# A change to a kernel

A Trainium2 kernel in raw Bass. Each change is traced through the code before it is run; then its result is given, and at the end why.

## The inputs

From the reference program:

~~~python
kernel_name = 'mk_seq_preln_d1_jaxref_r4_5c19c4'
~~~

The reference program's inputs, by name, type and shape:

~~~text
L0_attn_x: float32 [16, 512, 512]
L0_attn_Wq: float32 [256, 512]
L0_attn_Wk: float32 [256, 512]
L0_attn_Wv: float32 [512, 512]
L0_attn_Wog: float32 [512, 512]
L0_attn_Wig: float32 [8, 512]
L0_attn_big: float32 [8]
L0_attn_Wfg: float32 [8, 512]
L0_attn_bfg: float32 [8]
L0_attn_gamma: float32 [8, 64]
L0_attn_Wout: float32 [512, 512]
L0_ffn_w1: float32 [2048, 512]
L0_ffn_b1: float32 [2048]
L0_ffn_w2: float32 [512, 2048]
L0_ffn_b2: float32 [512]
~~~

## The kernel

This version passes the check below. Parts that the changes do not touch are left out, as marked.

~~~python
from contextlib import ExitStack
import concourse.bass as bass
from concourse import mybir
F32 = mybir.dt.float32
F16 = mybir.dt.float16
I32 = mybir.dt.int32
ALU = mybir.AluOpType
ACT = mybir.ActivationFunctionType
AX = mybir.AxisListType
RMAX = bass.bass_isa.ReduceOp.max
RADD = bass.bass_isa.ReduceOp.add
P = 128
# ... lines 13 to 19 left out
HI, LO = 0, 1
# ... lines 21 to 31 left out
def block_program(nc, x, Wq, Wk, Wv, Wog, Wig, big, Wfg, bfg, gamma, Wout, w1, b1, w2, b2, out):
    B, S, D = x.shape
    QK, DV_ALL = Wq.shape[0], Wv.shape[0]
    NH, DHV = gamma.shape
    DQ = QK // NH
    FF = w1.shape[0]
    T = S // P
    KD = D // P
    NF = FF // P
    HG = NH * DQ // P
    H4 = NH // HG
    VA = DHV + 1
    GATE_F = 32
# ... lines 45 to 50 stand in the diff
    assert (T, KD, HG, QK, DV_ALL) == (4, 4, 2, 256, D)
    HEADS = [g * H4 + h for h in range(H4) for g in range(HG)]
    U_GATE, U_V, U_K, U_Q, U_KTOK, U_O = 0, 1, 5, 7, 9, 12
    U_HT, U_Y, U_X = (16, 17, 18, 22), (19, 23, 26, 27), (20, 21, 24, 25)
# ... lines 55 to 61 left out
    with ExitStack() as ctx:
        def sb(name, shape, dt=F32):
            return ctx.enter_context(nc.sbuf_tensor(name, shape, dt))
        def pb(name):
            return ctx.enter_context(nc.psum_tensor(name, [P, 2, 512], F32))
        def sem(name):
            return ctx.enter_context(nc.semaphore(name))
        wT = sb("wT", [P, 2, KD, 4 * D], F16)
        wgT = sb("wgT", [P, 2, KD, GROWS], F16)
        w1T = sb("w1T", [P, KD, FF], F16)
        w2T = sb("w2T", [P, NF, D], F16)
        b1c = sb("b1c", [P, NF])
        b2r = sb("b2r", [P, D])
        gate_bias = sb("gate_bias", [GROWS, 1])
        ident = sb("ident", [P, P])
        ident16 = sb("ident16", [P, P], F16)
# ... lines 78 to 81 left out
        amax = sb("amax", [P, 6])
        pow2 = sb("pow2", [P, 6])
        wscale = sb("wscale", [P, 6])
# ... lines 85 to 91 stand in the diff
        x1b = sb("x1b", [P, T, D])
        xT = sb("xT", [P, 2, KD, S], F16)
        hoT = sb("hoT", [P, 2, KD, S], F16)
        x2T = sb("x2T", [P, 2, KD, S], F16)
# ... lines 96 to 104 left out
        g32 = sb("g32", [P, 2, S])
        gT = sb("gT", [P, 2, NF, S], F16)
# ... lines 107 to 112 left out
        gu, gl = g32[0:NH, 0, :], g32[0:NH, 1, :]
# ... lines 114 to 118 left out
        kq_parts = (cst[:, :, :, :].rearrange("p a g n -> p (a g n)")[:, 0:HG * S].bitcast(F16)
                    .rearrange("p (a g s) -> p a g s", a=2, g=HG))
        kst = hoT[:, :, :, :].rearrange("p a k s -> p (a k) s")
        def qst(b):
            return xres[:, :, :].bitcast(F16).rearrange("p t (a s) -> p (t a) s", s=S) if isinstance(b, int) and b == 0 \
                else gT[:, HI, NF - NH:NF, :]
        rows = gT[:, :, :, :].bitcast(F32).rearrange("p a n s -> p (a n s)").rearrange("p (n s) -> p n s", s=D)
# ... lines 126 to 132 stand in the diff
        s_dchain = sem("s_dchain")
        s_amax = sem("s_amax")
        s_allmax = sem("s_allmax")
        s_scales = sem("s_scales")
# ... lines 137 to 144 stand in the diff
        x_loaded, res_loaded = sem("x_loaded"), sem("res_loaded")
        r_stored, w_stored = sem("r_stored"), sem("w_stored")
        r_loaded = [sem(f"r_loaded{g}") for g in range(HG)]
# ... lines 148 to 151 left out
        pf_free = [sem("pf_free0"), sem("pf_free1")]
# ... lines 153 to 160 left out
        gate_dve, gate_act = sem("gate_dve"), sem("gate_act")
# ... lines 162 to 174 left out
        def skipped(b, use):
            return sum(u < use for u in U_X) if isinstance(b, int) and b == B - 1 else 0
# ... lines 177 to 179 left out
            return at(b, PA_USES // 2, (KD + use - skipped(b, use)) // 2)
        def pa_done(b, use):
            return at(b, PA_USES // 2, (KD + use - skipped(b, use)) // 2 + 1)
# ... lines 183 to 189 stand in the diff
            return slice(t * P, (t + 1) * P)
        def per_head(ap, n):
            return ap.rearrange("p (a h) -> p a h", h=H4).unsqueeze(3).to_broadcast([P, HG, H4, n])
        def heads(j):
            return ph[:, :, 0:H4 * VA].rearrange("p a (h v) -> p a h v", v=VA)[:, :, :, 0:DHV]
        def by_head(ap):
            return ap.rearrange("p (a h v) -> p a h v", a=HG, h=H4)
# ... lines 197 to 202 stand in the diff
            sp.dma_start(xin[:, :, :], x[0].rearrange("(t p) d -> p t d", p=P)).then_inc(x_loaded, 16)
            for g, parts in enumerate(((Wq, Wk), (Wv,), (Wog,), (Wout,))):
                n = 4 * g
                for w in parts:
                    k = w.shape[0] // P
                    sp.dma_start(rows[:, n:n + k, :], w.rearrange("(n p) d -> p n d", p=P)).then_inc(s_wload[g], 16)
                    n += k
                if g == 0:
# ... lines 211 to 215 left out
                    sp.dma_start(g32[:, 0, :], gamma.rearrange("h v -> (h v)").partition_broadcast(P)).then_inc(s_small, 16)
# ... lines 217 to 219 left out
            def stage_a(b):
                if isinstance(b, int) and b == 0:
# ... lines 222 to 225 left out
            def gate_rows(b):
                sp.wait_ge(r_ok, at(b, 1, 1))
                sp.dma_start(gate_r[b], th[0:NH, :]).then_inc(r_stored, 16)
                sp.wait_ge(gate_act, at(b, 5, 4))
# ... lines 230 to 245 left out
            def store(fb):
                for t in range(T):
                    use = U_F2 + t
                    sp.wait_ge(pf_free[use % 2], pf_done(fb, use))
                    sp.dma_start(out[fb, tok(t), :], x1b[:, t, :]).then_inc(out_stored[t], 16)
            next_x(0)
            gate_rows(0)
# ... lines 253 to 259 stand in the diff
                gate_rows(b)
                stage_a(b)
# ... lines 262 to 269 left out
        def _(pool):
# ... lines 271 to 281 left out
            nc.gpsimd.affine_select(out=ident[:, :], in_=ident[:, :], compare_op=ALU.not_equal, fill=1.0,
                                    base=0, pattern=[[-1, P]], channel_multiplier=1)
            nc.gpsimd.affine_select(out=causal[:, :], in_=causal[:, :], compare_op=ALU.is_ge, fill=MASKED,
                                    base=0, pattern=[[1, P]], channel_multiplier=-1)
            nc.gpsimd.affine_select(out=own_head[:, :], in_=own_head[:, :], compare_op=ALU.is_ge, fill=0.0,
                                    base=0, pattern=[[-DQ, H4]], channel_multiplier=1).then_inc(s_pchain, 1)
            pool.wait_ge(s_pchain, 2)
            nc.gpsimd.affine_select(out=own_head[:, :], in_=own_head[:, :], compare_op=ALU.is_ge, fill=0.0,
                                    base=DQ - 1, pattern=[[DQ, H4]], channel_multiplier=-1)
            nc.gpsimd.tensor_copy(ident16[:, :], ident[:, :]).then_inc(s_ident, 1)
            def w_sum(n):
                pool.wait_ge(s_asum, n + 1)
                nc.gpsimd.partition_all_reduce(thr[:, 1:2], thr[:, 0:1], P, RADD).then_inc(s_allsum, 1)
# ... lines 295 to 300 stand in the diff
                        pool.wait_ge(r_loaded[n // 2], at(b, 16, 16))
                    rows_of = dec[:, 2 * n:2 * n + 2, :].rearrange("p h (t s) -> p (h t) s", s=P)
# ... lines 303 to 308 stand in the diff
                nc.gpsimd.tensor_tensor(qw[:, :, :], qw[:, :, :], qT[:, :, P:S], ALU.mult).then_inc(qw_ok, 1)
            def head_norm(b, j):
# ... lines 311 to 314 left out
                nc.gpsimd.tensor_tensor(hc, hc, per_head(hinv[:, :], DHV), ALU.mult).then_inc(hn_ok, 1)
            def gated_lo(b, j):
                pool.wait_ge(ho_hi, at(b, T, j + 1))
                nc.gpsimd.tensor_tensor(hoT[:, LO, :, tok(j)], hog[j % 2].rearrange("p (k s) -> p k s", s=P),
                                        hoT[:, HI, :, tok(j)], ALU.subtract).then_inc(ho_lo, 1)
            def residual_bias(b, t):
                use = U_Y[t]
                pool.wait_ge(pa_free[use % 2], pa_done(b, use))
                if not (isinstance(b, int) and b == 0):
                    pool.wait_ge(out_stored[t], at(b, 16, 0))
                nc.gpsimd.tensor_tensor(x1b[:, t, :], xres[:, t, :], b2r[:, :], ALU.add).then_inc(x1b_ok, 1)
# ... lines 326 to 329 left out
            pool.wait_ge(s_amax, 1)
            nc.gpsimd.partition_all_reduce(pow2[:, :], amax[:, :], P, RMAX).then_inc(s_allmax, 1)
# ... lines 332 to 352 stand in the diff
            sequence(0, True)
            with pool.Fori(1, B - 1) as b:
# ... lines 355 to 357 left out
        def _(act):
            def weights_hi():
                act.wait_ge(s_scales, 1)
                for n in range(W_BANKS):
                    g, k = divmod(n, KD)
                    act.wait_ge(s_wfill, n + 1)
                    if g < 4:
                        nc.scalar.activation(wT[:, HI, k, g * D:(g + 1) * D], wbank[n % 4], ACT.Copy,
                                             scale=wscale[:, g:g + 1]).then_inc(s_whi, 1)
                    else:
                        nc.scalar.activation(wgT[:, HI, :, :], wbank[n % 4][:, 0:KD * GROWS].rearrange("p (k r) -> p k r", r=GROWS),
                                             ACT.Copy, scale=wscale[:, W_GATE:W_GATE + 1]).then_inc(s_whi, 1)
            def load_w1():
                for n in range(4):
# ... lines 372 to 389 stand in the diff
                    act.wait_ge(pa_fill, pa_filled(when, use))
                    nc.scalar.activation(xT[:, HI, k, :], pa[:, use % 2, :], ACT.Copy,
                                         scale=X_SCALE).then_inc(x_hi, 1)
            def gates(b):
# ... lines 394 to 397 left out
                nc.scalar.activation(ge, ge, ACT.Exp).then_inc(gate_act, 1)
                value(b, 0)
                act.wait_ge(gate_dve, at(b, 4, 2))
                nc.scalar.activation(gl, gu, ACT.Ln).then_inc(gate_act, 1)
# ... lines 402 to 404 left out
                nc.scalar.activation(stack[32:32 + NH, :], gu, ACT.Exp, scale=-1.0).then_inc(gate_act, 1)
                act.wait_ge(gate_dve, at(b, 4, 4))
                nc.scalar.activation(ge[:, 0:LATE], ge[:, 0:LATE], ACT.Exp).then_inc(gate_act, 1)
                nc.scalar.activation(stack[64:64 + NH, 0:LATE], gf[:, 0:LATE], ACT.Exp).then_inc(gate_act, 1)
                value(b, 3)
            def value(b, t):
                use = U_V + t
                act.wait_ge(pa_fill, pa_filled(b, use))
                nc.scalar.activation(vaug[:, t, :, 0:DHV], pa[:, use % 2, :].rearrange("p (h v) -> p h v", v=DHV),
                                     ACT.Copy, scale=evac[:, W_V:W_V + 1]).then_inc(pa_free[use % 2], 1)
# ... lines 415 to 424 left out
            def gate_columns(b):
                act.wait_ge(ph_fill, at(b, PH_USES, U_GT + 1))
                nc.scalar.activation(gtok[:, :, :, :], ph[:, 0, :].rearrange("p (t a h) -> p t a h", t=T, h=32)[:, :, 0:3, 0:NH],
                                     ACT.Copy).then_inc(ph_free, 1)
# ... lines 429 to 442 left out
            def decay(b, first):
                act.wait_ge(masked, at(b, NH // 2, first // 2 + 1))
                if first == 0:
                    act.wait_ge(ph_free, at(b, PH_USES, U_GT + 1))
                for h in (first, first + 1):
                    for j in range(T):
                        last = nc.scalar.activation(dec[:, h, tok(j)], dec[:, h, tok(j)], ACT.Exp,
                                                    bias=gtok[:, j, ROW_C, h:h + 1])
                    last.then_inc(d_ok, 1)
# ... lines 452 to 456 left out
            def gelu(fb, f):
# ... lines 458 to 461 left out
                if f == 0:
                    act.wait_ge(gate_act, at(fb, 5, 5))
                nc.scalar.activation(g32[:, f % 2, :], pf[:, use % 2, :], ACT.Gelu, bias=b1c[:, f:f + 1],
                                     scale=1.0 / X_SCALE).then_inc(pf_free[use % 2], 1)
                act.wait_ge(pf_free[use % 2], pf_done(fb, use))
                nc.scalar.activation(gT[:, HI, f, :], g32[:, f % 2, :], ACT.Copy,
# ... lines 468 to 471 left out
            def gated_hi(b, j):
                use = U_HT[j]
                act.wait_ge(pa_free[use % 2], pa_done(b, use))
                nc.scalar.activation(hoT[:, HI, :, tok(j)], hog[j % 2].rearrange("p (k s) -> p k s", s=P),
                                     ACT.Copy).then_inc(ho_hi, 1)
            def sequence(b, fb, ahead):
                gates(b)
# ... lines 479 to 508 stand in the diff
            sequence(0, None, True)
            with act.Fori(1, B - 1) as b:
# ... lines 511 to 517 left out
        def _(dve):
            def largest(g):
                dve.wait_ge(s_wload[g], 32 if g == W_QK else 16)
                if g == W_OUT:
                    dve.wait_ge(s_small, 80)
                    wo = rows[:, 4 * g:4 * g + 4, :]
                    nc.vector.tensor_tensor(wo, wo, g32[:, 0, :].unsqueeze(1).to_broadcast([P, 4, D]),
                                            ALU.mult).then_inc(s_dchain, 1)
                    dve.wait_ge(s_dchain, 1)
                if g == W_QK:
                    dve.wait_ge(s_ident, 1)
                nc.vector.tensor_reduce(amax[:, g:g + 1], rows[:, 4 * g:4 * g + 4, :], AX.XY, ALU.max,
                                        apply_absolute_value=True)
            def scales():
# ... lines 532 to 534 left out
                nc.vector.tensor_reduce(amax[:, W_GELU:W_GELU + 1], b1c[:, :], AX.X, ALU.max,
                                        apply_absolute_value=True).then_inc(s_amax, 1)
                dve.wait_ge(s_allmax, 1)
                nc.vector.tensor_scalar(pow2[:, W_GELU:W_GELU + 1], pow2[:, W_GELU:W_GELU + 1], float(D), None,
                                        ALU.add).then_inc(s_dchain, 1)
                dve.wait_ge(s_dchain, 2)
                bits = pow2[:, :].bitcast(I32)
                nc.vector.tensor_scalar(bits, bits, 0x7F800000, None, ALU.bitwise_and).then_inc(s_dchain, 1)
                dve.wait_ge(s_dchain, 3)
                nc.vector.tensor_scalar(pow2[:, :], pow2[:, :], 2.0 ** -100, 1.0 / TOP, ALU.max, ALU.mult).then_inc(s_dchain, 1)
                dve.wait_ge(s_dchain, 4)
                nc.vector.reciprocal(wscale[:, :], pow2[:, :])
                nc.vector.tensor_copy(winv[:, :], pow2[:, :])
                nc.vector.tensor_scalar(split_scale[:, 1:2], pow2[:, W_QK:W_QK + 1], 2.0 ** 9, pow2[:, W_QK:W_QK + 1],
                                        ALU.mult, ALU.mult)
                for g, c in ((W_QK, 1.0 / X_SCALE), (W_V, 1.0 / X_SCALE), (W_O, 1.0 / X_SCALE), (W_OUT, 1.0 / H_SCALE),
                             (W_GATE, 1.0 / (X_SCALE * CAP))):
                    nc.vector.tensor_scalar(evac[:, g:g + 1], pow2[:, g:g + 1], c, None, ALU.mult)
                nc.vector.tensor_scalar(evac[:, W_GELU:W_GELU + 1], pow2[:, W_QK:W_QK + 1], DQ ** -0.5 / X_SCALE, None,
                                        ALU.mult).then_inc(s_scales, 1)
                dve.wait_ge(s_scales, 1)
                nc.vector.tensor_scalar(split_scale[:, 0:1], wscale[:, W_QK:W_QK + 1], 2.0 ** -9, None, ALU.mult)
                nc.vector.tensor_scalar(split_scale[:, 1:2], split_scale[:, 1:2], 2.0 ** 9, None,
                                        ALU.mult).then_inc(s_dchain, 1)
            def weights_lo():
                for n in range(W_BANKS):
                    g, k = divmod(n, KD)
                    dve.wait_ge(s_whi, n + 1)
                    if g < 4:
                        hi, lo = (wT[:, part, k, g * D:(g + 1) * D] for part in (HI, LO))
                        src = wbank[n % 4]
                    else:
                        hi, lo = (wgT[:, part, :, :] for part in (HI, LO))
# ... lines 568 to 594 stand in the diff
                nc.vector.tensor_tensor(dev[:, :], st[:, :, 2], st[:, :, 5], ALU.add).then_inc(order, 1)
                dve.wait_ge(order, ch.next())
                nc.vector.tensor_scalar(mean[:, :], mean[:, :], 0.5, None, ALU.mult)
                nc.vector.scalar_tensor_tensor(dif[:, :], dif[:, :], 0.25, dif[:, :], ALU.mult, ALU.mult)
                nc.vector.tensor_scalar(dev[:, :], dev[:, :], 1.0 / D, LN_EPS, ALU.mult, ALU.add).then_inc(order, 1)
                dve.wait_ge(order, ch.next())
            def norm_stats(b):
# ... lines 602 to 608 left out
                nc.vector.tensor_tensor(ve1[:, :], dif1[:, :], dev1[:, :], ALU.add).then_inc(var1, 1)
            def norm_apply(b):
                dve.wait_ge(rstd1_ok, at(b, 1, 1))
                for t in range(T):
                    nc.vector.tensor_scalar(xin[:, t, :], xin[:, t, :], mean1[:, t:t + 1], rstd1[:, t:t + 1],
                                            ALU.subtract, ALU.mult).then_inc(xn_ok, 1)
            def split_lo(b, ks):
                for k in ks:
                    when, use = x_use(b, k)
                    dve.wait_ge(x_hi, at(b, KD, k + 1))
                    nc.vector.scalar_tensor_tensor(xT[:, LO, k, :], pa[:, use % 2, :], X_SCALE, xT[:, HI, k, :],
                                                   ALU.mult, ALU.subtract).then_inc(pa_free[use % 2], 1)
            def gate_decay(b, ch, between):
                dve.wait_ge(pa_free[U_GATE % 2], pa_done(b, U_GATE))
                nc.vector.tensor_scalar(ge, th[GATE_F:GROWS, :], CAP, None, ALU.mult).then_inc(dve_a, 1)
                dve.wait_ge(dve_a, ch.next())
                nc.vector.scalar_tensor_tensor(ge, ge, -1.0, ge, ALU.mult, ALU.min).then_inc(gate_dve, 1)
# ... lines 626 to 628 left out
                dve.wait_ge(gate_act, at(b, 5, 1))
                nc.vector.tensor_scalar(gu, ge, 1.0, None, ALU.add).then_inc(gate_dve, 1)
                dve.wait_ge(gate_dve, at(b, 4, 2))
                nc.vector.scalar_tensor_tensor(ge, gu, 1.0, ge, ALU.subtract, ALU.subtract).then_inc(dve_a, 1)
                dve.wait_ge(dve_a, ch.next())
                nc.vector.tensor_tensor(gf, gf, ge, ALU.add).then_inc(dve_a, 1)
                dve.wait_ge(dve_a, ch.next())
                dve.wait_ge(gate_act, at(b, 5, 2))
                nc.vector.tensor_tensor(gf, gf, gl, ALU.subtract).then_inc(dve_a, 1)
                dve.wait_ge(dve_a, ch.next())
                nc.vector.tensor_tensor_scan(gu, gf, gi, 0.0, ALU.add, ALU.max).then_inc(gate_dve, 1)
# ... lines 640 to 644 left out
                nc.vector.tensor_tensor(th[0:NH, :], gl, gu, ALU.subtract).then_inc(r_ok, 1)
                nc.vector.tensor_tensor(stack[0:NH, :], gi, gl, ALU.subtract).then_inc(dve_a, 1)
# ... lines 647 to 652 left out
                nc.vector.tensor_tensor(gf[:, 0:LATE].rearrange("h (c s) -> h c s", s=P),
                                        stack[0:NH, 0:LATE].rearrange("h (c s) -> h c s", s=P),
                                        th[0:NH, P - 1:LATE:P].unsqueeze(2).to_broadcast(list(chunks)),
                                        ALU.add).then_inc(gate_dve, 1)
                between[1]()
            def split_parts(b, ch, use, whole):
                for n in range(HG):
                    dve.wait_ge(pa_free[(use + n) % 2], pa_done(b, use + n))
                nc.vector.tensor_scalar(kq_parts[:, HI, :, :], whole, split_scale[:, 0:1], None, ALU.mult).then_inc(dve_a, 1)
                dve.wait_ge(dve_a, ch.next())
                nc.vector.scalar_tensor_tensor(kq_parts[:, LO, :, :], whole, split_scale[:, 0:1], kq_parts[:, HI, :, :],
                                               ALU.mult, ALU.subtract).then_inc(dve_a, 1)
# ... lines 665 to 704 left out
            def head_stats(b, j, ch):
# ... lines 706 to 717 left out
                nc.vector.tensor_scalar(den[:, :], den[:, :], MLSTM_EPS, None, ALU.add).then_inc(dve_a, 1)
                dve.wait_ge(dve_a, ch.next())
                nc.vector.tensor_tensor(by_head(cent[j % 2]), heads(j), per_head(hsum[:, :], DHV),
                                        ALU.subtract).then_inc(ph_free, 1)
                nc.vector.scalar_tensor_tensor(den[:, :], den[:, :], MLSTM_EPS, den[:, :], ALU.mult, ALU.mult).then_inc(dve_a, 1)
                dve.wait_ge(dve_a, ch.next())
                dve.wait_ge(sq_ok, at(b, T, j + 1))
                nc.vector.tensor_reduce(hsum[:, :], square.rearrange("p a (h v) -> p (a h) v", v=DHV), AX.X,
                                        ALU.add).then_inc(dve_a, 1)
# ... lines 727 to 729 left out
                nc.vector.scalar_tensor_tensor(hvar[:, :], hsum[:, :], 1.0 / DHV, den[:, :], ALU.mult,
                                               ALU.add).then_inc(hvar_ok, 1)
            def gated(b, j):
# ... lines 733 to 739 left out
                nc.vector.scalar_tensor_tensor(hog[j % 2].rearrange("p (k s) -> p k s", s=P),
                                               pa[:, use % 2, :].rearrange("p (k s) -> p k s", s=P), H_SCALE,
                                               sigT[:, :, tok(j)], ALU.mult, ALU.mult).then_inc(pa_free[use % 2], 1)
            def residual(b, t, ch):
# ... lines 744 to 747 left out
                nc.vector.scalar_tensor_tensor(xres[:, t, :], pa[:, use % 2, :], evac[:, W_OUT:W_OUT + 1], xres[:, t, :],
                                               ALU.mult, ALU.add).then_inc(pa_free[use % 2], 1)
# ... lines 750 to 752 left out
                if t == T - 1:
                    mean_var(st2, mean2, dif2, dev2, dve_a, ch)
                    nc.vector.tensor_tensor(ve2[:, :], dif2[:, :], dev2[:, :], ALU.add).then_inc(var2, 1)
            def norm2_apply(fb, tiles):
                dve.wait_ge(rstd2_ok, at(fb, 1, 1))
                for t in tiles:
                    dve.wait_ge(x1b_ok, at(fb, T, t + 1))
                    nc.vector.tensor_scalar(xres[:, t, :], xres[:, t, :], mean2[:, t:t + 1], rstd2[:, t:t + 1],
                                            ALU.subtract, ALU.mult).then_inc(xn2_ok, 1)
            def split2_lo(fb, ks):
                for k in ks:
                    use = U_T2 + k
                    dve.wait_ge(x2_hi, at(fb, KD, k + 1))
                    nc.vector.scalar_tensor_tensor(x2T[:, LO, k, :], pf[:, use % 2, :], X_SCALE, x2T[:, HI, k, :],
                                                   ALU.mult, ALU.subtract).then_inc(pf_free[use % 2], 1)
            def gelu_lo(fb, f):
                dve.wait_ge(g_hi, at(fb, NF, f + 1))
                nc.vector.scalar_tensor_tensor(gT[:, LO, f, :], g32[:, f % 2, :], wscale[:, W_GELU:W_GELU + 1],
                                               gT[:, HI, f, :], ALU.mult, ALU.subtract).then_inc(gs_ok, 1)
            def result(fb, t):
# ... lines 773 to 775 left out
                nc.vector.scalar_tensor_tensor(x1b[:, t, :], pf[:, use % 2, :], winv[:, W_GELU:W_GELU + 1], x1b[:, t, :],
                                               ALU.mult, ALU.add).then_inc(pf_free[use % 2], 1)
            def sequence(b, fb, ahead):
                ca = Chain(b, DVE_A)
                run_f = fb is not None
                gate_decay(b, ca, [lambda: norm2_apply(fb, (0, 1)) if run_f else None,
                                   lambda: norm2_apply(fb, (2, 3)) if run_f else None])
# ... lines 783 to 786 left out
                for h in range(H4):
                    stack_heads(kst, (HI, HI, LO, LO), h, k_ok)
# ... lines 789 to 793 left out
                for h in range(H4):
                    if run_f and h % 2 == 0:
                        split2_lo(fb, (h, h + 1))
# ... lines 797 to 809 stand in the diff
                    state(b, j)
# ... lines 811 to 817 stand in the diff
                done(0)
                head_stats(b, 0, ca)
# ... lines 820 to 839 stand in the diff
            norm_apply(0)
            largest(W_QK)
# ... lines 842 to 848 left out
            with dve.Fori(1, B - 1) as b:
# ... lines 850 to 858 left out
        def _(pe):
            PARTS = ((HI, HI), (HI, LO), (LO, HI))
            def weights():
# ... lines 862 to 865 left out
                for n in range(W_BANKS):
                    g, k = divmod(n, KD)
                    bank = wbank[n % 4]
                    if n >= 4:
                        pe.wait_ge(s_wfree[n % 4], n // 4)
                    for i in range(4):
                        if g < 4:
                            last = nc.tensor.transpose(bank[:, tok(i)], rows[:, 4 * g + i, tok(k)], ident[:, :])
                        else:
                            last = nc.tensor.transpose(bank[:, i * GROWS:(i + 1) * GROWS], th[:, tok(i)],
                                                       ident[0:GROWS, 0:GROWS])
# ... lines 877 to 892 stand in the diff
                    pe.wait_ge(pa_free[use % 2], count)
                return pa[:, use % 2, :]
            def take_pf(fb, use):
                pe.wait_ge(pf_free[use % 2], at(fb, PF, PF_SETUP + use // 2))
                return pf[:, use % 2, :]
            def take_ph(b, use):
                if not (isinstance(b, int) and b == 0 and use == 0):
                    pe.wait_ge(ph_free, at(b, PH_USES, use))
            def transposes(b, ks):
                for k in ks:
                    bank = take_pa(*x_use(b, k))
                    for t in range(T):
                        if k == 0:
                            pe.wait_ge(xn_ok, at(b, T, t + 1))
                        last = nc.tensor.transpose(bank[:, tok(t)], xin[:, t, tok(k)], ident[:, :])
                    last.then_inc(pa_fill, 1)
            def gates(b):
                bank = take_pa(b, U_GATE)
# ... lines 911 to 917 left out
            def features(b, use, col):
                bank = take_pa(b, use)
# ... lines 920 to 924 left out
            def tokens(b, use, src, t, col):
                bank = take_pa(b, use)
# ... lines 927 to 931 left out
            def gate_columns(b):
                take_ph(b, U_GT)
                pe.wait_ge(gate_act, at(b, 5, 5))
# ... lines 935 to 938 left out
            def key_tokens(b):
                for n in range(HG):
                    pe.wait_ge(pa_free[(U_K + n) % 2], pa_done(b, U_K + n))
                for j in range(T - 1):
                    bank = take_pa(b, U_KTOK + j)
# ... lines 944 to 984 left out
            def head_transposes(b, j):
                bank = take_pa(b, U_HT[j])
# ... lines 987 to 993 left out
            def transposes2(fb, ks):
                for k in ks:
                    bank = take_pf(fb, U_T2 + k)
# ... lines 997 to 1001 left out
            def up(fb, f):
                bank = take_pf(fb, U_F1 + f)
                for k in range(KD):
                    if f == 0:
                        pe.wait_ge(pf_free[(U_T2 + k) % 2], pf_done(fb, U_T2 + k))
# ... lines 1007 to 1010 left out
            def down(fb, t, fs):
                bank = take_pf(fb, U_F2 + t) if fs[0] == 0 else pf[:, (U_F2 + t) % 2, :]
# ... lines 1013 to 1021 left out
            def sequence(b, fb, ahead):
                def hidden(*fs):
                    if fb is not None:
                        for f in fs:
                            up(fb, f)
                def model(t, fs):
                    if fb is not None:
# ... lines 1029 to 1036 left out
                    features(b, U_Q + n, C_QK + n * P)
                key_tokens(b)
                for n in range(KD):
# ... lines 1040 to 1058 stand in the diff
                chunk(b, 1)
                model(1, SECOND)
                head_transposes(b, 0)
# ... lines 1062 to 1080 stand in the diff
            sequence(0, None, True)
            with pe.Fori(1, B - 1) as b:
# ... lines 1083 to 1090 left out
_FFN = ["w1", "b1", "w2", "b2"]
# ... lines 1092 to 1105 left out
~~~

## The check

Each version is built for the chip and then run in the instruction-level simulator with its race detector on. The run must end, and the outputs must be finite and agree with the reference within bounds. A version can fail by a data race, a semaphore race, a deadlock, NaN or inf, wrong values, a read of memory that it has not written, or a refusal by the build. The simulator fills memory that was never written with NaN and refuses most reads of bytes that still belong to an earlier tile. The race detector takes semaphore waits and drains, with what follows from them, as order. Queue order serves between TensorE's matmuls and transposes, except in the row-tile case below; on another engine it does not order a compute instruction's write after an earlier compute instruction's read, whatever the distance. It also counts as data races, when nothing orders them, two engines on one PSUM bank and 32-partition quadrant, reads included; two matmuls from different row tiles of one tiling mode into one bank and quadrant; and two Pool instructions in which different Q7 cores both read or both write the same 16 partitions, the cores being counted from each operand's start partition. A wait on an engine's compute instruction covers its earlier compute instructions. Most reads of SBUF or PSUM bytes last written under another tensor's name are refused, padding included.

## Change 1, to the kernel above

~~~diff
--- before.py
+++ after.py
@@ -45,6 +45,7 @@
     GROWS = GATE_F + NH
     ROW_C, ROW_EM, ROW_G = range(3)
     STACK = 2 * 32 + NH
+    UNITS = FF * D // (P * D)
     LATE = S - P
     C_QK, C_V, C_O, C_OUT = 0, D, 2 * D, 3 * D
     W_QK, W_V, W_O, W_OUT, W_GATE, W_GELU = range(6)
@@ -85,7 +86,7 @@
         winv = sb("winv", [P, 6])
         split_scale = sb("split_scale", [P, 2])
         evac = sb("evac", [P, 6])
-        asum = sb("asum", [P, 16])
+        asum = sb("asum", [P, UNITS // 2])
         thr = sb("thr", [P, 4])
         xin = sb("xin", [P, T, D])
         xres = sb("xres", [P, T, D])
@@ -126,7 +127,7 @@
         pa, pf, ps, ph = pb("pa"), pb("pf"), pb("ps"), pb("ph")
         s_wload = [sem(f"s_wload{g}") for g in range(5)]
         s_small = sem("s_small")
-        s_w12 = [sem("s_w1load"), sem("s_w2load")]
+        s_w12 = [[sem(f"s_w{w}load{n}") for n in range(4)] for w in (1, 2)]
         s_const = sem("s_const")
         s_ident = sem("s_ident")
         s_pchain = sem("s_pchain")
@@ -137,8 +138,10 @@
         s_whi = sem("s_whi")
         s_wfill = sem("s_wfill")
         s_wfree = [sem(f"s_wfree{n}") for n in range(4)]
+        s_abs = sem("s_abs")
         s_asum = sem("s_asum")
         s_allsum = sem("s_allsum")
+        s_thr = sem("s_thr")
         s_low = sem("s_low")
         s_tern = sem("s_tern")
         s_ufill = sem("s_ufill")
@@ -183,7 +186,7 @@
         def x_use(b, k):
             return (b - 1, U_X[k]) if not (isinstance(b, int) and b == 0) else (-1, k + PA_USES - KD)
         PF = PF_USES // 2
-        PF_SETUP = 16
+        PF_SETUP = UNITS // 2
         def pf_done(fb, use):
             return at(fb, PF, PF_SETUP + use // 2 + 1)
         def tok(t):
@@ -197,6 +200,12 @@
         wbank = [pa[:, 0, :], pa[:, 1, :], ps[:, 0, :], ps[:, 1, :]]
         W_BANKS = 4 * KD + 1
         W_READ = [(W_BANKS - n + 3) // 4 for n in range(4)]
+        def tern(u):
+            return x2T[:, HI, u % 4, :]
+        def low(u):
+            return x2T[:, LO, u % 4, :]
+        def pair_bank(q):
+            return pf[:, q % 2, :].bitcast(F16).rearrange("p (u k c) -> p u k c", u=2, c=P)
         block = ctx.enter_context(nc.Block())
         @block.sync
         def _(sp):
@@ -253,7 +262,7 @@
             for n in range(4):
                 sp.wait_ge(s_tern, 4 * (n + 1))
                 sp.dma_start(rows[:, 4 * n:4 * n + 4, :],
-                             w2.rearrange("(n p) (c d) -> p n c d", p=P, d=D)[:, n, :, :]).then_inc(s_w12[1], 16)
+                             w2.rearrange("(n p) (c d) -> p n c d", p=P, d=D)[:, n, :, :]).then_inc(s_w12[1][n], 16)
             stage_a(0)
             with sp.Fori(1, B - 1) as b:
                 next_x(b)
@@ -295,6 +304,13 @@
             def layer_norm(b):
                 pool.wait_ge(var1, at(b, 1, 1))
                 nc.gpsimd.tensor_tensor(rstd1[:, :], ve1[:, :], half[:, 0:T], ALU.pow).then_inc(rstd1_ok, 1)
+            def ternary_low(w, units):
+                for u in units:
+                    if u == 0:
+                        pool.wait_ge(s_thr, w + 1)
+                    if UNITS * w + u >= 4:
+                        pool.wait_ge(s_tern, UNITS * w + u - 3)
+                    nc.gpsimd.tensor_scalar(low(u), rows[:, u, :], thr[:, 3:4], None, ALU.is_le).then_inc(s_low, 1)
             def decay(b):
                 for n in range(NH // 2):
                     if n % 2 == 0:
@@ -303,6 +319,7 @@
                     nc.gpsimd.tensor_tensor(rows_of, rows_of,
                                             causal[:, :].unsqueeze(1).to_broadcast([P, 2 * T, P]),
                                             ALU.add).then_inc(masked, 1)
+            def weigh_queries(b):
                 pool.wait_ge(fcol_ok, at(b, 1, 1))
                 pool.wait_ge(pa_free[(U_Q + 1) % 2], pa_done(b, U_Q + 1))
                 pool.wait_ge(pa_free[U_Q % 2], pa_done(b, U_Q))
@@ -332,21 +349,32 @@
             def sequence(b, ahead):
                 if ahead:
                     layer_norm(b + 1)
-                if isinstance(b, int) and b == 0:
+                first = isinstance(b, int) and b == 0
+                decay(b)
+                if first:
                     w_sum(0)
-                decay(b)
-                if isinstance(b, int) and b == 0:
+                    ternary_low(0, range(UNITS))
+                weigh_queries(b)
+                if first:
                     w_sum(1)
                 head_norm(b, 0)
                 head_norm(b, 1)
                 gated_lo(b, 0)
+                if first:
+                    ternary_low(1, range(0, 4))
                 head_norm(b, 2)
                 gated_lo(b, 1)
+                if first:
+                    ternary_low(1, range(4, 8))
                 head_norm(b, 3)
                 residual_bias(b, 0)
                 gated_lo(b, 2)
+                if first:
+                    ternary_low(1, range(8, 12))
                 residual_bias(b, 1)
                 gated_lo(b, 3)
+                if first:
+                    ternary_low(1, range(12, UNITS))
                 residual_bias(b, 2)
                 residual_bias(b, 3)
                 layer_norm2(b)
@@ -372,18 +400,29 @@
                     act.wait_ge(s_wfree[n], W_READ[n])
                 for n in range(4):
                     act.dma_start(rows[:, 4 * n:4 * n + 4, :],
-                                  w1.rearrange("(n p) d -> p n d", p=P)[:, 4 * n:4 * n + 4, :]).then_inc(s_w12[0], 16)
-            def ternary_out(w):
-                with act.Fori(0, 8) as i:
-                    for p in range(2):
-                        u = i * 2 + p
-                        act.wait_ge(s_ufill, i * 2 + (16 * w + p + 1))
-                        src = pf[:, p, 0:D // 2].bitcast(F16).rearrange("p (k c) -> p k c", c=P)
-                        if w == 0:
-                            dst = w1T[:, :, bass.ds(u * P, P)]
-                        else:
-                            dst = w2T[:, bass.ds((i * 2 + p) % 4 * 4, 4), bass.ds((i * 2 + p) // 4 * P, P)]
-                        nc.scalar.activation(dst, src, ACT.Copy).then_inc(pf_free[p], 1)
+                                  w1.rearrange("(n p) d -> p n d", p=P)[:, 4 * n:4 * n + 4, :]).then_inc(s_w12[0][n], 16)
+            def absolute_sums(w):
+                for n in range(UNITS // 2):
+                    if n % 2 == 0:
+                        act.wait_ge(s_w12[w][n // 2], 16)
+                    if w == 0 and n == 0:
+                        act.wait_ge(gate_act, 5)
+                    else:
+                        act.wait_ge(s_abs, UNITS // 2 * w + n)
+                    if w == 1 and n == 0:
+                        act.wait_ge(s_asum, 1)
+                    nc.scalar.activation(g32[:, :, :], rows[:, 2 * n:2 * n + 2, :], ACT.Abs,
+                                         accum_out=asum[:, n:n + 1]).then_inc(s_abs, 1)
+            def ternary_out(w, pairs):
+                for q in pairs:
+                    act.wait_ge(s_ufill, UNITS // 2 * w + q + 1)
+                    if w == 0:
+                        dst = w1T[:, :, 2 * q * P:(2 * q + 2) * P].rearrange("p k (u c) -> p u k c", c=P)
+                        src = pair_bank(q)
+                    else:
+                        dst = w2T[:, 8 * (q % 2):8 * (q % 2) + 8, q // 2 * P:(q // 2 + 1) * P]
+                        src = pair_bank(q).rearrange("p u k c -> p (u k) c")
+                    nc.scalar.activation(dst, src, ACT.Copy).then_inc(pf_free[q % 2], 1)
             def split_hi(b, ks):
                 for k in ks:
                     when, use = x_use(b, k)
@@ -479,30 +518,41 @@
                 keys(b)
                 gate_columns(b)
                 queries(b)
+                run_f = fb is not None
+                if not run_f:
+                    absolute_sums(0)
                 for n in range(KD):
                     decay(b, 2 * n)
                     output_gate(b, n)
-                    if fb is not None and n >= 2:
+                    if run_f and n >= 2:
                         split2_hi(fb, (2 * n - 4, 2 * n - 3))
-                if fb is not None:
+                if run_f:
                     for f in range(NF):
                         gelu(fb, f)
                 else:
-                    ternary_out(0)
-                    ternary_out(1)
+                    ternary_out(0, range(8))
+                    absolute_sums(1)
                 sigmoids(b)
                 squares(b, 0)
                 squares(b, 1)
                 gated_hi(b, 0)
+                if not run_f:
+                    ternary_out(1, (0, 1))
                 squares(b, 2)
                 gated_hi(b, 1)
                 squares(b, 3)
+                if not run_f:
+                    ternary_out(1, (2, 3))
                 gated_hi(b, 2)
                 if ahead:
                     split_hi(b + 1, (0, 1))
+                if not run_f:
+                    ternary_out(1, (4, 5))
                 gated_hi(b, 3)
                 if ahead:
                     split_hi(b + 1, (2, 3))
+                if not run_f:
+                    ternary_out(1, (6, 7))
             split_hi(0, range(KD))
             weights_hi()
             load_w1()
@@ -568,27 +618,20 @@
                         src = wbank[n % 4][:, 0:KD * GROWS].rearrange("p (k r) -> p k r", r=GROWS)
                     nc.vector.scalar_tensor_tensor(lo, src, wscale[:, g:g + 1], hi, ALU.mult,
                                                    ALU.subtract).then_inc(s_wfree[n % 4], 1)
-            def ternary(w):
-                dve.wait_ge(s_w12[w], 64)
-                base = 5 + 3 * w
-                nc.vector.tensor_reduce(asum[:, :], rows, AX.X, ALU.add, apply_absolute_value=True).then_inc(s_dchain, 1)
-                dve.wait_ge(s_dchain, base + 1)
+            def threshold(w):
+                dve.wait_ge(s_abs, UNITS // 2 * (w + 1))
                 nc.vector.tensor_reduce(thr[:, 0:1], asum[:, :], AX.X, ALU.add).then_inc(s_asum, 1)
                 dve.wait_ge(s_allsum, w + 1)
                 nc.vector.tensor_scalar(thr[:, 2:3], thr[:, 1:2], 1.0 / (FF * D), 0.7, ALU.mult, ALU.mult).then_inc(s_dchain, 1)
-                dve.wait_ge(s_dchain, base + 2)
-                nc.vector.tensor_scalar(thr[:, 3:4], thr[:, 2:3], -1.0, None, ALU.mult).then_inc(s_dchain, 1)
-                dve.wait_ge(s_dchain, base + 3)
-                with dve.Fori(0, 8) as i:
-                    for p in range(2):
-                        u = i * 2 + p
-                        unit = rows[:, bass.ds(u, 1), :].rearrange("p a d -> p (a d)")
-                        tern, low = x2T[:, HI, p, :], x2T[:, LO, p, :]
-                        nc.vector.tensor_scalar(low, unit, thr[:, 3:4], None, ALU.is_le).then_inc(s_low, 1)
-                        dve.wait_ge(s_low, i * 2 + (16 * w + p + 1))
-                        nc.vector.scalar_tensor_tensor(tern, unit, thr[:, 2:3], low, ALU.is_ge,
-                                                       ALU.subtract).then_inc(s_tern, 1)
-                    dve.wait_ge(s_ufill, i * 2 + (16 * w + 2))
+                dve.wait_ge(s_dchain, 6 + w)
+                nc.vector.tensor_scalar(thr[:, 3:4], thr[:, 2:3], -1.0, None, ALU.mult).then_inc(s_thr, 1)
+            def ternary(w, units):
+                for u in units:
+                    dve.wait_ge(s_low, UNITS * w + u + 1)
+                    if UNITS * w + u >= 4:
+                        dve.wait_ge(s_ufill, (UNITS * w + u) // 2 - 1)
+                    nc.vector.scalar_tensor_tensor(tern(u), rows[:, u, :], thr[:, 2:3], low(u), ALU.is_ge,
+                                                   ALU.subtract).then_inc(s_tern, 1)
             def mean_var(st, mean, dif, dev, order, ch):
                 nc.vector.tensor_tensor(mean[:, :], st[:, :, 1], st[:, :, 4], ALU.add)
                 nc.vector.tensor_tensor(dif[:, :], st[:, :, 1], st[:, :, 4], ALU.subtract)
@@ -797,13 +840,15 @@
                     stack_heads(qst(b), (HI, LO, HI, LO), h, kq_ok)
                 dve.wait_ge(kq_ok, at(b, H4, H4))
                 if not run_f:
-                    ternary(0)
+                    threshold(0)
                 def hidden(*fs):
                     if run_f:
                         for f in fs:
                             gelu_lo(fb, f)
                 hidden(0, 1)
                 for n in range(NH):
+                    if not run_f:
+                        ternary(0, (2 * n, 2 * n + 1))
                     weigh(b, n)
                     hidden(2 + n)
                 for j in range(T - 1):
@@ -811,7 +856,7 @@
                     hidden(NH + 2 + j)
                 hidden(13, 14, 15)
                 if not run_f:
-                    ternary(1)
+                    threshold(1)
                 def done(t):
                     if run_f:
                         result(fb, t)
@@ -820,20 +865,28 @@
                 head_stats(b, 1, ca)
                 gated(b, 0)
                 done(1)
+                if not run_f:
+                    ternary(1, range(0, 4))
                 head_stats(b, 2, ca)
                 gated(b, 1)
                 head_stats(b, 3, ca)
                 done(2)
+                if not run_f:
+                    ternary(1, range(4, 8))
                 gated(b, 2)
                 residual(b, 0, ca)
                 if ahead:
                     split_lo(b + 1, (0, 1))
                 gated(b, 3)
+                if not run_f:
+                    ternary(1, range(8, 12))
                 residual(b, 1, ca)
                 if ahead:
                     split_lo(b + 1, (2, 3))
                 residual(b, 2, ca)
                 done(3)
+                if not run_f:
+                    ternary(1, range(12, UNITS))
                 residual(b, 3, ca)
                 assert ca.n == DVE_A, ca.n
             norm_stats(0)
@@ -877,16 +930,16 @@
                     last.then_inc(s_wfill, 1)
                 for n in range(4):
                     pe.wait_ge(s_wfree[n], W_READ[n])
-            def ternary_transpose(w):
-                with pe.Fori(0, 8) as i:
-                    for p in range(2):
-                        pe.wait_ge(s_tern, i * 2 + (16 * w + p + 1))
-                        bank = pf[:, p, 0:D // 2].bitcast(F16)
+            def ternary_transpose(w, pairs):
+                for q in pairs:
+                    n = UNITS // 2 * w + q
+                    pe.wait_ge(s_tern, 2 * n + 2)
+                    if n >= 2:
+                        pe.wait_ge(pf_free[q % 2], n // 2)
+                    for i in range(2):
                         for k in range(KD):
-                            last = nc.tensor.transpose(bank[:, tok(k)], x2T[:, HI, p, tok(k)], ident16[:, :])
-                        last.then_inc(s_ufill, 1)
-                    for p in range(2):
-                        pe.wait_ge(pf_free[p], i + (8 * w + 1))
+                            last = nc.tensor.transpose(pair_bank(q)[:, i, k, :], tern(2 * q + i)[:, tok(k)], ident16[:, :])
+                    last.then_inc(s_ufill, 1)
             def take_pa(b, use):
                 count = pa_taken(b, use)
                 if not (isinstance(count, int) and count == 0):
@@ -1040,19 +1093,17 @@
                     features(b, U_O + n, C_O + n * P)
                     if fb is not None and n >= 2:
                         transposes2(fb, (2 * n - 4, 2 * n - 3))
-                if fb is None:
-                    ternary_transpose(0)
                 outer(b, 0)
                 hidden(0, 1)
                 for n in range(NH):
                     scores(b, n)
+                    if fb is None:
+                        ternary_transpose(0, (n,))
                     hidden(2 + n)
                 for j in range(1, T - 1):
                     hidden(NH + 1 + j)
                     outer(b, j)
                 hidden(12, 13, 14, 15)
-                if fb is None:
-                    ternary_transpose(1)
                 model(0, ALL)
                 chunk(b, 0)
                 model(1, FIRST)
@@ -1062,19 +1113,27 @@
                 chunk(b, 2)
                 model(2, FIRST)
                 head_transposes(b, 1)
+                if fb is None:
+                    ternary_transpose(1, (0, 1))
                 chunk(b, 3)
                 model(2, SECOND)
                 head_transposes(b, 2)
+                if fb is None:
+                    ternary_transpose(1, (2, 3))
                 project(b, 0)
                 if ahead:
                     transposes(b + 1, (0, 1))
                 model(3, FIRST)
                 head_transposes(b, 3)
                 project(b, 1)
+                if fb is None:
+                    ternary_transpose(1, (4, 5))
                 if ahead:
                     transposes(b + 1, (2, 3))
                 model(3, SECOND)
                 project(b, 2)
+                if fb is None:
+                    ternary_transpose(1, (6, 7))
                 project(b, 3)
             transposes(0, range(KD))
             weights()
~~~

### Trace

1. The diff in order.
 - `UNITS = FF * D // (P * D)`.
 - `asum` becomes `[P, UNITS // 2]`.
 - `s_w12` becomes a 2 by 4 list, and `s_abs` and `s_thr` are added.
 - `PF_SETUP` goes from 16 to `UNITS // 2`.
 - `tern(u)` and `low(u)` use four slots each in `x2T`. `pair_bank(q)` uses a whole `pf` bank as F16.
 - SP increments `s_w12[1][n]`.
 - Pool gains `ternary_low`, the query part is split out of `decay`, and `w_sum(0)` moves behind `decay`.
 - ACT gains `absolute_sums` (writes `g32` and `asum`) and an unrolled `ternary_out`.
 - DVE gets `threshold` and `ternary`. PE gets a pairwise `ternary_transpose`. All are interleaved into batch 0.

2. Sizes. `hidden(NH + 2 + j)` for j = 0..2 followed by `hidden(13, 14, 15)` gives NH = 8. Sixteen `rows` units give UNITS = NF = 16. So `asum` has 8 columns, and `absolute_sums` writes n = 0..7. All are written before `threshold` reads them after `s_abs >= 8`. `pair_bank` holds 2·4·128 = 1024 F16, which is 2 KiB, exactly one bank.

3. Do the indices keep the weights' layout? For w1, unit u = 2q+i goes to columns uP..; the destination view `p u k c` over `2*q*P:(2*q+2)*P` does that. For w2, unit u = 4n+c with n = q//2 and c = 2(q%2)+i. Its F index is 4c+k = 8(q%2)+4i+k, which is what `8*(q%2)` and `(u k)` give. Both agree. ACT takes three free dimensions here, as in `gate_columns`.

4. Is `PF_SETUP = 8` right? Each bank gets pairs q = p, p+2, p+4, p+6 for w = 0 and 1, so 8 increments. `take_pf` for bank 0 and bank 1 therefore waits for at least 8, which also covers every write of `w1T` and `w2T`. PE's own wait `n // 2` for n = 2 is 1 (pair 0 read), for n = 9 is 4, and for n = 15 is 7 (pairs 1, 3, .., 13). Each one is the previous reader of that bank, so ACT and PE do not meet in it. Transposes of 2-byte elements never accumulate, as the Trainium skill says on PSUM, so clearing the bank's bits eight times per pair does no harm.

5. Slots in `x2T`. With v = 16w+u, `tern(u)` overwrites what pair v//2-2 read and waits `s_ufill >= v//2-1`: v = 4 gives 1, v = 18 gives 8, v = 30 gives 14. Correct. `low(u)` overwrites what tern v-4 read and waits `s_tern >= v-3`: v = 4 gives 1, v = 31 gives 28. Correct. The definitions that might alias slots 2 and 3 are left out.

6. Does `g32` still have a reader when ACT uses it as scratch? `gu` and `gl` live there. The first Abs waits `gate_act >= 5`. The ACT instructions behind it waited `gate_dve` 4, which follows DVE's `th` and `stack` reads of `gl` and `gu`. ACT's own read of `gu` is covered by the count. Later Abs instructions wait the preceding `s_abs`; w = 1, n = 0 waits 8. In batch 0 no printed code uses `g32` between the two. In batch 1 DVE writes `gu` after it has waited `s_abs >= 16`. Closed.

7. Is `asum` rewritten too early? w = 1 waits `s_asum >= 1`, which is raised by the reduce that read it.

8. Is `thr` safe across w? `thr[:, 2:3]` is rewritten by DVE after DVE itself read it in `ternary(0)`, and queue order does not serve there. `threshold(1)` waits `s_abs >= 16`; ACT waited `s_w12[1][3]`; SP issued that DMA after `s_tern >= 16`. So the reads are done. `thr[:, 3:4]` is read by Pool, whose `s_low` DVE waited up to 16. Column 0 is guarded by `s_allsum` 1 and column 1 by `s_asum` 2. `s_dchain` holds 5 before, so 6+w is right with one increment per w.

9. `rows`: SP overwrites piece n after `s_tern >= 4(n+1)`. Each tern follows its `s_low`, and `s_abs >= 8` came before, so ACT, Pool and DVE have all read it. Pool's first read for w = 1 waits `s_thr >= 2`, which reaches back through `s_abs` to all four DMA completions. Each piece has its own semaphore, so no wait is ambiguous. In batch 1 ACT writes `gT` after `s_ufill` 16, hence after `s_tern` 32 and `s_low` 32. DVE's `x2T` low writes follow `x2_hi` on that same chain.

10. Deadlock in w = 0? Pool runs `decay(0)`, which waits `r_loaded`, before `w_sum(0)` and `ternary_low(0)`. The issue of those loads is left out; `gate_rows(0)` stands before SP's `s_tern` waits, and `stage_a(0)` after them. ACT's `absolute_sums(0)` needs only DMAs issued earlier and `gate_act`. DVE `ternary` for n needs pair n-2, and PE does that pair after `scores(n-2)`. PE pair n needs tern 2n+2, which precedes `weigh(n)`, and ACT's read of pair n-2. ACT reaches `ternary_out(0)` after decay and output gates, which need Pool's `masked` and PE's earlier `features`. No loop. `weigh_queries` now follows low(15), which needs `s_tern` 12; nothing printed in the scores needs `qw_ok`.

11. Deadlock before w = 1? ACT `absolute_sums(1)` needs `s_tern` 16 through SP. DVE finishes that in the weigh loop with PE and ACT progressing. Pool's `w_sum(1)` follows `weigh_queries`. Closed.

12. Deadlock in the tail, units 0..3. DVE stands after `gated(0)`. Pool's low 0..3 follow `gated_lo(0)`, which needs ACT `gated_hi(0)` only. PE pairs 0 and 1 follow `head_transposes(1)`, which needs `head_norm(1)`, done earlier. ACT reads these pairs before `squares(2)`. DVE `head_stats(2)` needs `squares(2)`, and the terns precede it. No loop.

13. Middle of the tail, units 8..11. DVE stands after `gated(3)`. Pool's lows follow `residual_bias(0)` and `gated_lo(2)`, both fed by earlier DVE work. PE pairs 4 and 5 follow `project(1)`, whose bank (use 23) is freed by `split_lo` on use 21, earlier on DVE. ACT reads them before `gated_hi(3)`, which PE does not need yet. Units 4..7 pass likewise, after `head_stats(3)`.

14. Last units, 12..15. Pool's lows follow `residual_bias(1)` and `gated_lo(3)`; the latter needs `gated_hi(3)`, which is behind pairs 4 and 5. DVE does the terns after `residual(2)`, which needs `project(2)`, which stands before pairs 6 and 7 on PE. The final `project(3)` follows. No loop.

15. Legality and values. Pool touches only SBUF (`rows`, `low`, `thr`). Abs is a filler function in every table set, by the Trainium skill on ScalarE, and the accumulator output sums fp32 along the free dimension. Summing over two units per column changes only rounding of the threshold. DVE's two SBUF inputs start on partition 0.

16. Weighing. Every new reuse closes on a count or a chain. The riskiest access is the ACT scratch write to `g32` over `gu` and `gl`, closed by `act.wait_ge(gate_act, 5)`. What remains open is the left-out aliasing and load placement. The forecast is a pass.

Verdict before the run: it passes the check (chance of passing: 82 in 100).

### Result

The version passed the check.

## Why change 1 passed

A near version failed with a semaphore race:

~~~text
SemaphoreRace: Activation (I-620) waits for semaphore $106 s_w1load >= 16, which can be met by Activation (I-584) (incremented it to 16) and also by Activation (I-587) (incremented it to 64): on hardware the wait may pass after either.
~~~

From that version to this one:

~~~diff
--- before.py
+++ after.py
@@ -128,5 +128,5 @@
         s_wload = [sem(f"s_wload{g}") for g in range(5)]
         s_small = sem("s_small")
-        s_w12 = [sem("s_w1load"), sem("s_w2load")]
+        s_w12 = [[sem(f"s_w{w}load{n}") for n in range(4)] for w in (1, 2)]
         s_const = sem("s_const")
         s_ident = sem("s_ident")
@@ -263,5 +263,5 @@
                 sp.wait_ge(s_tern, 4 * (n + 1))
                 sp.dma_start(rows[:, 4 * n:4 * n + 4, :],
-                             w2.rearrange("(n p) (c d) -> p n c d", p=P, d=D)[:, n, :, :]).then_inc(s_w12[1], 16)
+                             w2.rearrange("(n p) (c d) -> p n c d", p=P, d=D)[:, n, :, :]).then_inc(s_w12[1][n], 16)
             stage_a(0)
             with sp.Fori(1, B - 1) as b:
@@ -401,9 +401,9 @@
                 for n in range(4):
                     act.dma_start(rows[:, 4 * n:4 * n + 4, :],
-                                  w1.rearrange("(n p) d -> p n d", p=P)[:, 4 * n:4 * n + 4, :]).then_inc(s_w12[0], 16)
+                                  w1.rearrange("(n p) d -> p n d", p=P)[:, 4 * n:4 * n + 4, :]).then_inc(s_w12[0][n], 16)
             def absolute_sums(w):
                 for n in range(UNITS // 2):
                     if n % 2 == 0:
-                        act.wait_ge(s_w12[w], 16 * (n // 2 + 1))
+                        act.wait_ge(s_w12[w][n // 2], 16)
                     if w == 0 and n == 0:
                         act.wait_ge(gate_act, 5)
@@ -541,7 +541,7 @@
                 squares(b, 2)
                 gated_hi(b, 1)
+                squares(b, 3)
                 if not run_f:
                     ternary_out(1, (2, 3))
-                squares(b, 3)
                 gated_hi(b, 2)
                 if ahead:
@@ -861,6 +861,4 @@
                     if run_f:
                         result(fb, t)
-                    elif t > 0:
-                        ternary(1, range(4 * t - 4, 4 * t))
                 done(0)
                 head_stats(b, 0, ca)
@@ -868,8 +866,12 @@
                 gated(b, 0)
                 done(1)
+                if not run_f:
+                    ternary(1, range(0, 4))
                 head_stats(b, 2, ca)
                 gated(b, 1)
                 head_stats(b, 3, ca)
                 done(2)
+                if not run_f:
+                    ternary(1, range(4, 8))
                 gated(b, 2)
                 residual(b, 0, ca)
@@ -877,4 +879,6 @@
                     split_lo(b + 1, (0, 1))
                 gated(b, 3)
+                if not run_f:
+                    ternary(1, range(8, 12))
                 residual(b, 1, ca)
                 if ahead:
~~~

The easiest place to break was the piecewise wait for the weight loads. `absolute_sums` now starts on two units of `rows` as soon as their DMA has landed, while other DMAs of the matrix may still be in flight. In the near version all four incremented one semaphore and the wait was `act.wait_ge(s_w12[w], 16 * (n // 2 + 1))`. The message shows the result: the wait `s_w1load >= 16` can be met by I-584, which brought it to 16 in that run, and also by I-587, which brought it to 64.

The deciding rule is on the Trainium skill's DMA page and in the message. A DMA adds its 16 in pieces from engines that finish independently, and completion is not FIFO per issuing engine, so while several are in flight a partial count on a shared semaphore does not say which DMA landed. Before the change, `dve.wait_ge(s_w12[w], 64)` waited for the total, which only all four can reach.

The passing version increments `s_w12[0][n]` and `s_w12[1][n]` and waits `act.wait_ge(s_w12[w][n // 2], 16)`: one semaphore per piece, one DMA on each. The near diff also moves `squares(b, 3)` ahead of `ternary_out(1, (2, 3))` and `ternary(1, ...)` for units 8..11 ahead of `residual(b, 1, ca)`; the other `ternary(1, ...)` calls keep their place in the order. The message says nothing about those moves.

The trace in hindsight. The forecast was right. Step 9 decided it: "Each piece has its own semaphore, so no wait is ambiguous", which is exactly what the near version lacked. Steps 3, 4, 5 and 8 recount correctly: bank counts of 8, slot waits, and `s_dchain` at 6 and 7. Steps 10 to 14 place the interleaved calls without a cycle, and the run ended.

Step 5 left the definitions in `x2T` that might alias slots 2 and 3 unseen; step 10 left the issue of the `r_loaded` loads unseen; step 6 rests partly on left-out ACT and DVE lines around `gl` and `gu`. The pass settles these doubts for the simulator; the chip is not run.

To carry over. When a wait for the total of several DMAs is split into waits per piece, check that each piece has its own semaphore, or that each later piece's increments are ordered after the earlier piece's increments or after the wait for them: otherwise a partial count on a shared one does not tell which DMA has landed.
